# A change to a kernel

A Trainium2 kernel in raw Bass. Each change is traced through the code before it is run; then its result is given, and at the end why.

## The inputs

The reference program's inputs, by name, type and shape:

~~~text
x: float32 [2, 512, 128]
ctx_1024: float32 [2, 32, 128]
mask_BxSxS2_bf0: bool [2, 512, 32]
mask_BxS2_bf0: bool [2, 32]
mask_Bx1xSxS2_if1: int32 [2, 1, 512, 32]
L0_attn_qkv_w: float32 [384, 128]
L0_attn_qkv_b: float32 [384]
L0_attn_proj_w: float32 [128, 128]
L0_attn_proj_b: float32 [128]
L0_xattn_Wq: float32 [128, 128]
L0_xattn_bq: float32 [128]
L0_xattn_Wk: float32 [128, 128]
L0_xattn_bk: float32 [128]
L0_xattn_Wv: float32 [128, 128]
L0_xattn_bv: float32 [128]
L0_xattn_Wo: float32 [128, 128]
L0_xattn_bo: float32 [128]
L0_ffn_w1: float32 [512, 128]
L0_ffn_b1: float32 [512]
L0_ffn_w2: float32 [128, 512]
L0_ffn_b2: float32 [128]
L1_attn_Wq: float32 [128, 128]
L1_attn_Wk: float32 [128, 128]
L1_attn_Wv: float32 [128, 128]
L1_attn_Wo: float32 [128, 128]
L1_attn_bo: float32 [128]
L1_xattn_Wv: float32 [128, 128]
L1_xattn_Wk: float32 [128, 128]
L1_xattn_Wq: float32 [128, 128]
L1_xattn_Wo: float32 [128, 128]
L1_xattn_bo: float32 [128]
L1_ffn_W1: float32 [512, 128]
L1_ffn_b1: float32 [512]
L1_ffn_W2: float32 [128, 512]
L1_ffn_b2: float32 [128]
~~~

## The kernel

This version passes the check below. Parts that the changes do not touch are left out, as marked.

~~~python
from contextlib import ExitStack
import numpy as np
import concourse.bass as bass
from concourse import mybir
from concourse.alu_op_type import AluOpType as ALU
F32 = mybir.dt.float32
BF16 = mybir.dt.bfloat16
U8 = mybir.dt.uint8
I32 = mybir.dt.int32
ACT = mybir.ActivationFunctionType
AX = mybir.AxisListType
RMAX = bass.bass_isa.ReduceOp.max
RADD = bass.bass_isa.ReduceOp.add
B, S, D, H, S2, F = 2, 512, 128, 16, 32, 512
HD = D // H
P = 128
NT = B * S // P
TB = S // P
# ... lines 19 to 24 stand in the diff
_c = 0
for _n, _w in (("qkv", 384), ("proj", D), ("xq0", D), ("xk0", D), ("xv0", D), ("xo0", D), ("aq", D), ("ak", D),
# ... lines 27 to 31 left out
C_COLS = 4 + FC
R_AT = {}
_c = 0
for _n, _w in (("qkv_b", 384), ("xbv", D), ("res0", D), ("res1", D), ("res2", D), ("res3", D), ("res4", D), ("res5", D), ("g_b1", F)):
    R_AT[_n] = (_c, _c + _w)
    _c += _w
# ... lines 38 to 44 stand in the diff
K_COLS = _c
def constants():
    k = np.zeros((P, K_COLS), np.float32)
    p = np.arange(P)
    def put(name, a):
        k[:, K_AT[name][0]:K_AT[name][1]] = a.reshape(P, -1)
# ... lines 51 to 63 stand in the diff
    for j in range(4):
        v[:, j, :D] = (p[None, :] // HD == 4 * j + p[:, None] // S2)
        v[:, j, D:] = (np.arange(H)[None, :] == 4 * j + p[:, None] // S2)
# ... lines 67 to 72 stand in the diff
ITEMS = ([(1, 0, h) for h in range(H)] + [(p, b, h) for h in range(H) for p, b in ((2, 0), (1, 1))]
         + [(2, 1, h) for h in range(H)])
def build(nc, x, xT, wT, cols, rows, consts, ctxT, w1, w2, g1, g2, m0, m1, out):
    ctx = ExitStack()
    with ctx:
        def sb(name, shape, dt=F32):
            return ctx.enter_context(nc.sbuf_tensor(name, shape, dt))
        names = {}
        def sem(name):
            if name not in names:
# ... lines 83 to 88 stand in the diff
        C = sb("C", [P, C_COLS])
        R = sb("R", [P, R_COLS])
        K = sb("K", [P, K_COLS])
        XT = [sb(f"XT{i}", [P, T]) for i in range(2)]
        X = [sb(f"X{i}", [P, NT, D]) for i in range(2)]
# ... lines 94 to 96 left out
        mv = sb("mv", [P, NT, 2])
        rstd = sb("rstd", [P, NT])
        half = sb("half", [P, NT])
        varp = sb("varp", [P, NT])
        ATT = sb("ATT", [P, NT, D])
        ATTT = sb("ATTT", [P, T])
        identB = sb("identB", [P, P], BF16)
        causalB = sb("causalB", [P, P], BF16)
        causalTB = sb("causalTB", [P, P], BF16)
        repB = sb("repB", [S2, H * S2], BF16)
# ... lines 107 to 117 stand in the diff
        den = sb("den", [P, B, 2, TB * H])
        sums = sb("sums", [P, B, 2])
# ... lines 120 to 123 left out
        fa = sb("fa", [P, B, TB * H])
# ... lines 125 to 135 left out
        mpad = mwords[:, :].bitcast(U8)[:, T:T + B]
        padf = sb("padf", [S2, B])
        mraw1 = sb("mraw1", [S2, T], I32)
# ... lines 139 to 158 stand in the diff
        gsum = sb("gsum", [P, 2])
# ... lines 160 to 169 stand in the diff
        sc1 = sb("sc1", [P, FC])
        isc1 = sb("isc1", [P, FC])
# ... lines 172 to 179 left out
        def k(name):
            return K[:, K_AT[name][0]:K_AT[name][1]]
        def tile(t, n=P):
            return slice(t * n, (t + 1) * n)
        def heads(a):
            return a.unsqueeze(2).to_broadcast([P, a.shape[1], HD])
        def split(a, n):
            return a.rearrange("p (a b) -> p a b", b=n)
        block = ctx.enter_context(nc.Block())
        @block.sync
        def _(sp):
            sp.dma_start(XT[0][:, :], xT).then_inc(sem("xT_loaded"), 16)
            sp.dma_start(w("qkv"), wT[:, 0:384]).then_inc(sem("qkv_loaded"), 16)
            sp.dma_start(C[:, :], cols).then_inc(sem("cols_loaded"), 16)
            sp.dma_start(R[:, :], rows.partition_broadcast(P)).then_inc(sem("rows_loaded"), 16)
            sp.dma_start(K[:, :], consts).then_inc(sem("consts_loaded"), 16)
            sp.dma_start(X[0][:, :, :], x.rearrange("b (t p) d -> p (b t) d", p=P)).then_inc(sem("x_loaded"), 16)
            sp.dma_start(W[:, 384:W_COLS], wT[:, 384:W_COLS]).then_inc(sem("w_loaded"), 16)
            sp.dma_start(CT[:, :], ctxT).then_inc(sem("ctx_loaded"), 16)
            sp.dma_start(mwords[:, :], m0).then_inc(sem("m0_loaded"), 16)
            sp.dma_start(mraw1[:, :], m1).then_inc(sem("m1_loaded"), 16)
            for n, a in (("w1n", w1), ("w2n", w2), ("g1n", g1), ("g2n", g2)):
# ... lines 202 to 208 stand in the diff
        def _(pool):
            chain = [0]
            def step(ins):
                chain[0] += 1
                ins.then_inc(sem("pool_step"), 1)
# ... lines 214 to 220 stand in the diff
            nc.gpsimd.tensor_copy(identB[:, :], k("ident")).then_inc(sem("identB_ready"), 1)
            nc.gpsimd.tensor_copy(causalB[:, :], k("causal"))
            nc.gpsimd.tensor_copy(causalTB[:, :], k("causalT")).then_inc(sem("causal_ready"), 1)
            nc.gpsimd.tensor_copy(repB[:, :], k("rep")[0:S2, :]).then_inc(sem("rep_ready"), 1)
            pool.wait_ge(sem("rows_loaded"), 16)
            pool.wait_ge(sem("x_loaded"), 16)
            nc.gpsimd.tensor_tensor(XB[:, :, :], X[0][:, :, :], row("res0").unsqueeze(1).to_broadcast([P, NT, D]),
                                    ALU.add).then_inc(sem("xb_ready"), 1)
# ... lines 229 to 235 left out
            for b in range(B):
                sl = slice(b * S, (b + 1) * S)
                step(nc.gpsimd.tensor_scalar(mf[:, sl], mraw0[:, sl], padf[:, b:b + 1], NEG, ALU.add, ALU.mult))
            step(nc.gpsimd.tensor_copy(MB[:, 0, :], mf[:, :]))
            step(nc.gpsimd.tensor_scalar(mf[:, :], mraw1[:, :], 0.0, -1e20, ALU.is_equal, ALU.mult))
# ... lines 241 to 251 stand in the diff
            pool.wait_ge(sem("half_set"), 1)
            ln_pool(0)
# ... lines 254 to 256 left out
                nc.gpsimd.partition_all_reduce(gall[:, n:n + 1], gsum[:, n:n + 1], P, RADD).then_inc(sem("gall_ready"), 1)
            pool.wait_ge(sem("xmax_ready"), 1)
# ... lines 259 to 293 stand in the diff
                nc.scalar.activation(xk[:, n, :], ps[:, 7, n * 64:n * 64 + 64], ACT.Identity,
                                     bias=C[:, 3:4] if n == 0 else 0.0).then_inc(sem("xk_ready"), 1)
# ... lines 296 to 301 left out
            for b in range(B):
                act.wait_ge(sem("qkv_biased"), TB * (b + 1))
                sl = QKV[:, b * TB:(b + 1) * TB, 0:2 * D]
                nc.scalar.activation(sl, sl, ACT.Sigmoid).then_inc(sem("fqk_tok"), 1)
            act.wait_ge(sem("eps_set"), 1)
            for b in range(B):
                act.wait_ge(sem("con_psum"), b + 1)
                nc.scalar.activation(fa[:, b, :], ps[:, b, 0:TB * H], ACT.Sigmoid,
                                     bias=eps1[:, 0:1]).then_inc(sem("alloc_ready"), 1)
# ... lines 311 to 318 left out
            for n in range(FC * B):
                j, b = n // B, n % B
                act.wait_ge(sem("fh_psum"), n + 1)
                nc.scalar.activation(HH[:, j * T + b * S:j * T + (b + 1) * S], bank(n % 4), ACT.Relu,
# ... lines 323 to 336 stand in the diff
                    at = 3 * (n % 2)
                    nc.scalar.activation(PE_[:, done % 2, :], ps[:, at:at + 3, :].rearrange("p a b -> p (a b)")[:, 0:HEADW],
                                         ACT.Exp, scale=SCALE).then_inc(sem("aexp_ready"), 1)
# ... lines 340 to 345 left out
            nc.scalar.copy(XQT[:, :], bank(4).bitcast(BF16)).then_inc(sem("gxT_ready"), 1)
            for t in range(NT + 1):
                if t < NT:
                    act.wait_ge(sem("gh_biased"), t + 1)
                    sl = HH[:, t * F:(t + 1) * F]
                    nc.scalar.activation(sl, sl, ACT.Gelu).then_inc(sem("gh_ready"), 1)
                if t >= 1:
# ... lines 353 to 356 left out
                    nc.scalar.copy(HQT[:, u % 2, :], bank(4 + u % 2).bitcast(BF16)[:, 0:F]).then_inc(sem("ghT_ready"), 1)
        @block.vector
        def _(dve):
            chain = [0]
            def step(ins):
                chain[0] += 1
                ins.then_inc(sem("dve_step"), 1)
                dve.wait_ge(sem("dve_step"), chain[0])
            def layer_norm(l, residual):
                dst = X[(l + 1) % 2]
                for b in range(B):
                    for t in range(b * TB, (b + 1) * TB):
                        residual(t)
# ... lines 370 to 407 stand in the diff
                    step(nc.vector.tensor_reduce(wam[:, at:at + FC], split(WN[n][:, :], D), AX.X, ALU.max,
                                                 apply_absolute_value=True))
                    c = FC
# ... lines 411 to 415 left out
                for j in range(c):
                    sl = slice(j * F // c, (j + 1) * F // c)
                    step(nc.vector.tensor_scalar(wtmp[:, sl], WN[n][:, sl], winv[:, at + j:at + j + 1], ROUND, ALU.mult, ALU.add))
                nc.vector.tensor_scalar(WQ[n][:, :], wtmp[:, :], ROUND, None, ALU.subtract).then_inc(sem(n + "_quantised"), 1)
# ... lines 420 to 427 left out
            for n in range(2):
                for b in range(B):
                    dve.wait_ge(sem("xv_psum"), 2 * B)
                    src = ps[:, 6, tile(2 * n + b)]
# ... lines 432 to 439 left out
            for t in range(NT):
                dve.wait_ge(sem("qkv_psum"), t + 1)
                nc.vector.tensor_tensor(QKV[:, t, :], ps[:, 4 + t % 4, 0:3 * D], row("qkv_b"), ALU.add).then_inc(sem("qkv_biased"), 1)
            for b in range(B):
                dve.wait_ge(sem("fqk_ready"), b + 1)
                sl = slice(b * S, (b + 1) * S)
                nc.vector.tensor_scalar(QE[:, sl], QT[:, sl], 1e-6, None, ALU.add)
                nc.vector.tensor_scalar(KE[:, sl], KT[:, sl], 1e-6, None, ALU.add)
                nc.vector.tensor_scalar(wden[:, b, 0, :], k("head16"), ksum[:, b:b + 1], None, ALU.mult)
                step(nc.vector.tensor_scalar(wden[:, b, 1, :], k("head16"), qsum[:, b:b + 1], None, ALU.mult))
                nc.vector.scalar_tensor_tensor(wden[:, b, :, :], k("head16").unsqueeze(1).to_broadcast([P, 2, H]), 1e-6,
                                               wden[:, b, :, :], ALU.mult, ALU.add).then_inc(sem("wden_ready"), 1)
# ... lines 452 to 458 left out
                    step(nc.vector.tensor_tensor(wcon[:, b, a, :], ps[:, 2 + b, tile(a, H)], k("head16"), ALU.mult))
                    step(nc.vector.tensor_reduce(sums[:, b, a:a + 1], wcon[:, b, a, :], AX.X, ALU.add))
                    step(nc.vector.tensor_scalar(sums[:, b, a:a + 1], sums[:, b, a:a + 1], 1e-6, None, ALU.add))
                    last = nc.vector.tensor_scalar(wcon[:, b, a, :], k("head16"), sums[:, b, a:a + 1], None, ALU.mult)
# ... lines 463 to 475 left out
            for b in range(B):
                dve.wait_ge(sem("kv_psum"), b + 1)
                nc.vector.tensor_tensor(kvm[:, b, :], ps[:, 4 + b, 0:D], k("headblk"), ALU.mult).then_inc(sem("kvm_ready"), 1)
                step(nc.vector.reciprocal(zr[:, b, :], ps[:, 4 + b, D:D + H]))
                dve.wait_ge(sem("alloc_ready"), b + 1)
                step(nc.vector.scalar_tensor_tensor(fa[:, b, :], fa[:, b, :], float(S), den[:, b, 0, :], ALU.mult, ALU.mult))
                step(nc.vector.tensor_tensor(split(fa[:, b, :], H), split(fa[:, b, :], H),
                                             zr[:, b, :].unsqueeze(1).to_broadcast([P, TB, H]), ALU.mult))
# ... lines 484 to 490 stand in the diff
            quantise_int8("w1n", True, 0)
            quantise_int8("w2n", False, FC)
            for n, g in enumerate(("g1n", "g2n")):
# ... lines 494 to 496 left out
            for n, g in enumerate(("g1n", "g2n")):
# ... lines 498 to 501 left out
                step(nc.vector.tensor_scalar(wtmp[:, :], wtmp[:, :], -1.0, ROUND, ALU.max, ALU.add))
                step(nc.vector.tensor_scalar(WQ[g][:, :], wtmp[:, :], ROUND, None, ALU.subtract))
                nc.vector.tensor_copy(WQ[g][:, 0:2], WQ[g][:, 0:2]).then_inc(sem(g + "_quantised"), 1)
# ... lines 505 to 517 stand in the diff
            step(nc.vector.reciprocal(isc1[:, :], sc1[:, :]))
            step(nc.vector.tensor_tensor(bq1[:, :], C[:, 4:4 + FC], isc1[:, :], ALU.mult))
            step(nc.vector.tensor_scalar(bq1[:, :], bq1[:, :], ROUND, ROUND, ALU.add, ALU.subtract))
# ... lines 521 to 531 left out
            for j in range(FC):
                sl = slice(j * T, (j + 1) * T)
                step(nc.vector.tensor_scalar(HH[:, sl], HH[:, sl], fs[:, 7:8], ROUND, ALU.mult, ALU.add))
                nc.vector.tensor_scalar(HQ[:, sl], HH[:, sl], ROUND, 255.0, ALU.subtract, ALU.min).then_inc(sem("hq_ready"), 1)
# ... lines 536 to 539 left out
            step(nc.vector.tensor_scalar(brow[:, :], brow[:, :], ROUND, ROUND, ALU.add, ALU.subtract))
# ... lines 541 to 579 stand in the diff
            cross(4, 1)
            layer_norm(4, attn_residual(4, 4))
# ... lines 582 to 588 stand in the diff
            step(nc.vector.tensor_scalar(tsc[:, 0, :], tsc[:, 0, :], ws[:, 5:6], None, ALU.mult))
            for t in range(NT):
                last = nc.vector.tensor_scalar(xqf[:, tile(t)], X[1][:, t, :], tsc[:, 1, t:t + 1], ROUND, ALU.mult, ALU.add)
            step(last)
            nc.vector.tensor_scalar(XQ[:, :], xqf[:, :], ROUND, 127.0, ALU.subtract, ALU.min).then_inc(sem("gx_ready"), 1)
            for t in range(NT + 1):
                if t < NT:
                    dve.wait_ge(sem("gh_psum"), t + 1)
                    nc.vector.scalar_tensor_tensor(HH[:, t * F:(t + 1) * F], bank(t % 4), tsc[:, 0, t:t + 1], row("g_b1"),
                                                   ALU.mult, ALU.add).then_inc(sem("gh_biased"), 1)
# ... lines 599 to 616 left out
        def _(pe):
            mm = nc.tensor.matmul
            def project(dst, name, src, b):
# ... lines 620 to 669 stand in the diff
                mm(ps[:, 7, n * 64:n * 64 + 64], w(f"xk{n}"), CT[:, :], start=True, stop=True).then_inc(sem("xk_psum"), 1)
# ... lines 671 to 683 left out
            for t in range(NT):
                if t >= 4:
                    pe.wait_ge(sem("qkv_biased"), t - 3)
                mm(ps[:, 4 + t % 4, 0:3 * D], XT[0][:, tile(t)], w("qkv"), start=True, stop=True).then_inc(sem("qkv_psum"), 1)
# ... lines 688 to 710 left out
            pe.wait_ge(sem("qkv_biased"), NT)
# ... lines 712 to 734 left out
            for n, g in enumerate(("w1n", "w2n", "g1n", "g2n")):
                pe.wait_ge(sem(g + "_quantised"), 1)
                for j in range(FC):
                    last = nc.tensor.transpose(bank(n).bitcast(BF16)[:, tile(j)], WQ[g][:, tile(j)], identB[:, :])
                last.then_inc(sem("wT_psum"), 1)
            pe.wait_ge(sem("wT_ready"), 4)
            pe.wait_ge(sem("xq_ready"), 1)
            for n in range(FC * B):
                j, b = n // B, n % B
                if n >= 4:
                    pe.wait_ge(sem("fh_ready"), n - 3)
                mm(bank(n % 4), WQT["w1n"][:, tile(j)], XQT[:, b * S:(b + 1) * S], start=True, stop=True).then_inc(sem("fh_psum"), 1)
            mm(ps[:, 4, 0:D], ws[:, FC:FC + 1].to_broadcast([P, P]), k("ident"), start=True, stop=True).then_inc(sem("srow_psum"), 1)
            pe.wait_ge(sem("hq_ready"), FC)
            for b in range(B):
                for i in range(TB):
                    t = b * TB + i
# ... lines 752 to 768 stand in the diff
            count = {1: 0, 2: 0}
            freed = []
            pending = []
            def weigh(b, h, c):
                pe.wait_ge(sem("aexp_ready"), c + 1)
                for i in range(TB):
                    o = ps[:, 6 + i // 2, ((i % 2) * H + h) * (HD + 1):((i % 2) * H + h + 1) * (HD + 1)]
                    for kt in range(i + 1):
                        at = COL2[kt] + (i - kt) * P
                        last = mm(o, PE_[:, c % 2, at:at + P], VA[:, b * TB + kt, h, :], start=(kt == 0), stop=(kt == i))
                last.then_inc(sem("pv_done"), 1)
            for n, (pas, b, h) in enumerate(ITEMS):
                if pas == 2 and h == 0:
# ... lines 782 to 812 stand in the diff
                freed.append(("max_ready" if pas == 1 else "aexp_ready", count[pas]))
# ... lines 814 to 828 left out
            for t in range(NT + 2):
                if t < NT:
                    if t >= 4:
                        pe.wait_ge(sem("gh_biased"), t - 3)
                    mm(bank(t % 4), XQT[:, tile(t)], WQT["g1n"][:, :], start=True, stop=True).then_inc(sem("gh_psum"), 1)
# ... lines 834 to 846 left out
                        last = mm(bank(6 + u // TB)[:, tile(u % TB)], HQT[:, u % 2, tile(j)], WQT["g2n"][:, tile(j)],
                                  start=(j == 0), stop=(j == FC - 1))
# ... lines 849 to 883 left out
~~~

## The check

Each version is built for the chip and then run in the instruction-level simulator with its race detector on. The run must end, and the outputs must be finite and agree with the reference within bounds. A version can fail by a data race, a semaphore race, a deadlock, NaN or inf, wrong values, a read of memory that it has not written, or a refusal by the build. The simulator fills memory that was never written with NaN and refuses most reads of bytes that still belong to an earlier tile.

## Change 1, to the kernel above

~~~diff
--- before.py
+++ after.py
@@ -19,6 +19,7 @@
 T = B * S
 FC = F // P
 SCALE = 1.0 / float(np.sqrt(HD))
+ATTN = {0: 0, 1: 1, 3: 2, 4: 3}
 ROUND = 1.5 * 2.0 ** 23
 NEG = -1e30
 W_AT = {}
@@ -38,7 +39,7 @@
 R_COLS = _c
 K_AT = {}
 _c = 0
-for _n, _w in (("ident", P), ("headblk", P), ("head16", H), ("group", 4), ("causal", P), ("causalT", P), ("sel", 4 * P),
+for _n, _w in (("ident", P), ("headblk", P), ("head16", H), ("pairmask", 2), ("causal", P), ("causalT", P),
                ("blkK", H * S2), ("blkV", 4 * (D + H)), ("rep", H * S2)):
     K_AT[_n] = (_c, _c + _w)
     _c += _w
@@ -51,13 +52,10 @@
     put("ident", np.eye(P))
     put("headblk", (p[:, None] // HD == p[None, :] // HD))
     put("head16", (p[:, None] // HD == np.arange(H)[None, :]))
-    put("group", (p[:, None] // HD % 4 == np.arange(4)[None, :]))
+    put("pairmask", (p[:, None] // HD % 2 == np.arange(2)[None, :])
+        & ((p[:, None] < 16 * PRODUCTS) | ((p[:, None] // 16 == PRODUCTS) & (p[:, None] % HD < 3))))
     put("causal", np.where(p[None, :] > p[:, None], NEG, 0.0))
     put("causalT", np.where(p[:, None] > p[None, :], NEG, 0.0))
-    sel = np.zeros((P, 4, P))
-    for g in range(4):
-        sel[g::32, g, :] = 1.0
-    put("sel", sel)
     hk = np.arange(H * S2)
     put("blkK", (p[:, None] // HD == hk[None, :] // S2))
     v = np.zeros((P, 4, D + H))
@@ -67,6 +65,11 @@
     put("blkV", v)
     put("rep", np.where(p[:, None] < S2, p[:, None] == hk[None, :] % S2, 0.0))
     return k
+PRODUCTS = 6
+STACKS = ((0, 3, 0, 0), (3, 2, 0, 1), (5, 1, 0, 2))
+PAIRS = H // 2
+ROWS1 = 16 * PRODUCTS
+ROWS2 = ROWS1 + 16
 COL1 = {3: 0, 2: 512, 0: 896, 1: 1024}
 COL2 = {0: 0, 1: 512, 3: 896, 2: 1024}
 HEADW = 1280
@@ -83,6 +86,7 @@
                 names[name] = ctx.enter_context(nc.semaphore(name))
             return names[name]
         ps = ctx.enter_context(nc.psum_tensor("ps", [P, 8, 512], F32))
+        bounce = nc.dram_tensor("bounce", (2, B, P, 3, S), BF16, kind="Internal").ap()
         def bank(n):
             return ps[:, n, :]
         W = sb("W", [P, W_COLS])
@@ -107,11 +111,25 @@
         eps1 = sb("eps1", [P, 1])
         HH = sb("HH", [P, FC * T])
         QKV = HH[:, 0:NT * 3 * D].rearrange("p (t c) -> p t c", t=NT)
-        KG = HH[:, :].rearrange("p (g n) -> p g n", g=4)
+        KS = HH[:, :].bitcast(BF16).rearrange("p (h n) -> p h n", h=PAIRS)
+        scratch = sb("scratch", [P, 3 * T])
+        KT, QE, KE = (scratch[:, i * T:(i + 1) * T] for i in range(3))
+        SS = scratch[:, 0:T].rearrange("p (a h k) -> p a h k", a=2, h=H)
+        PP = scratch[:, T:2 * T].rearrange("p (a n) -> p a n", a=2)
+        PT = scratch[:, 2 * T:3 * T].rearrange("p (a n) -> p a n", a=2)
+        parts = scratch[:, :].bitcast(BF16).rearrange("p (a c n) -> p a c n", a=2, c=3)
+        QC, KC = parts[:, 0], parts[:, 1]
+        KUall = [sb(f"KU{u}", [P, PAIRS * T], BF16) for u in range(2)]
+        KU = [a[:, :].rearrange("p (h n) -> p h n", h=PAIRS) for a in KUall]
+        HQ = KUall[0][:, 0:FC * T]
+        XQ = KUall[0][:, 4 * T:5 * T]
+        XQT = KUall[0][:, 5 * T:6 * T]
+        xqf = KUall[0][:, 6 * T:8 * T].bitcast(F32)
+        WNAMES = ("w1n", "w2n", "g1n", "g2n")
+        WN = {n: KUall[1][:, 2 * F * i:2 * F * (i + 1)].bitcast(F32) for i, n in enumerate(WNAMES)}
+        WQ = {n: KUall[1][:, F * (8 + i):F * (9 + i)] for i, n in enumerate(WNAMES)}
+        wtmp = KUall[1][:, 12 * F:14 * F].bitcast(F32)
         QT = sb("QT", [P, T])
-        KT = sb("KT", [P, T])
-        QE = sb("QE", [P, T])
-        KE = sb("KE", [P, T])
         qsum = sb("qsum", [P, B])
         ksum = sb("ksum", [P, B])
         wden = sb("wden", [P, B, 2, H])
@@ -139,20 +157,17 @@
         mf = sb("mf", [S2, T])
         MB = sb("MB", [S2, 2, T], BF16)
         xmax = sb("xmax", [P, NT, H])
-        SS = sb("SS", [P, 2, H, S2])
-        PP = sb("PP", [P, 2, H * S2])
-        PT = sb("PT", [P, 2, H * S2])
         xz = sb("xz", [P, 2, H])
         xv = sb("xv", [P, 2, H])
         VA = sb("VA", [P, NT, H, HD + 1])
-        negm = sb("negm", [P, NT, P])
-        negmT = sb("negmT", [P, T])
+        rest = sb("rest", [P, 2, S])
+        QS = sb("QS", [P, PAIRS, T], BF16)
+        negm = sb("negm", [P, NT, H])
+        nrest = sb("nrest", [P, 2, TB * H])
+        NS = sb("NS", [P, NT, H, HD], BF16)
         PE_ = sb("PE_", [P, 2, HEADW])
         rz = sb("rz", [P, TB * H])
-        WN = {n: sb(n, [P, F]) for n in ("w1n", "w2n", "g1n", "g2n")}
-        WQ = {n: sb(n + "q", [P, F], BF16) for n in WN}
         WQT = {n: sb(n + "t", [P, F], BF16) for n in WN}
-        wtmp = sb("wtmp", [P, F])
         wam = sb("wam", [P, 8])
         ws = sb("ws", [P, 8])
         winv = sb("winv", [P, 8])
@@ -160,10 +175,6 @@
         gall = sb("gall", [P, 2])
         fs = sb("fs", [P, 16])
         fall = sb("fall", [P, 2])
-        xqf = sb("xqf", [P, T])
-        XQ = sb("XQ", [P, T], BF16)
-        XQT = sb("XQT", [P, T], BF16)
-        HQ = sb("HQ", [P, FC * T], BF16)
         HQT = sb("HQT", [P, 2, F], BF16)
         hmax = sb("hmax", [P, 8])
         bq1 = sb("bq1", [P, FC])
@@ -202,7 +213,21 @@
                 src = a.rearrange("(j p) d -> p j d", p=P) if a.shape[0] == F else a
                 dst = split(WN[n][:, :], D) if a.shape[0] == F else WN[n][:, :]
                 sp.dma_start(dst, src).then_inc(sem(n + "_loaded"), 16)
-            sp.wait_ge(sem("ln5_applied"), NT)
+            sp.wait_ge(sem("ks_ones"), 1)
+            for b in range(B):
+                sl = slice(b * S, (b + 1) * S)
+                for n, (name, src, dst) in enumerate((("q", QC, QS), ("k", KC, KS))):
+                    sp.wait_ge(sem(f"{name}_split"), b + 1)
+                    sp.dma_start(bounce[n, b, :, :, :], src[:, :, sl]).then_inc(sem(f"{name}_out{b}"), 16)
+                for n, (name, src, dst) in enumerate((("q", QC, QS), ("k", KC, KS))):
+                    sp.wait_ge(sem(f"{name}_out{b}"), 16)
+                    stored = bounce[n, b, :, :, :].rearrange("(h r) c n -> c r h n", r=16)
+                    for at, count, part_q, part_k in STACKS:
+                        for i in range(count):
+                            part = part_q + i if n == 0 else part_k
+                            sp.dma_start(dst[16 * (at + i):16 * (at + i) + 16, :, sl], stored[part, :, :, :]
+                                         ).then_inc(sem(f"{name}_stacked{b}"), 16)
+            sp.wait_ge(sem("ln_applied"), NT * 5 + NT)
             sp.dma_start(out.rearrange("b (t p) d -> p (b t) d", p=P), X[0][:, :, :]).then_inc(sem("stored"), 16)
             sp.wait_ge(sem("stored"), 16)
         @block.gpsimd
@@ -214,7 +239,7 @@
                 pool.wait_ge(sem("pool_step"), chain[0])
             nc.gpsimd.memset(half[:, :], -0.5).then_inc(sem("half_set"), 1)
             nc.gpsimd.memset(ones[:, :], 1.0).then_inc(sem("ones_set"), 1)
-            nc.gpsimd.memset(negm[:, :, :], 0.0).then_inc(sem("negm_cleared"), 1)
+            nc.gpsimd.memset(NS[:, :, :, :], 0.0).then_inc(sem("ns_cleared"), 1)
             nc.gpsimd.memset(eps1[:, :], 1e-6).then_inc(sem("eps_set"), 1)
             nc.gpsimd.memset(VA[:, :, :, HD:HD + 1], 1.0).then_inc(sem("va_ones"), 1)
             pool.wait_ge(sem("consts_loaded"), 16)
@@ -241,11 +266,11 @@
             nc.gpsimd.tensor_copy(MB[:, 1, :], mf[:, :]).then_inc(sem("masks_ready"), 1)
             def ln_pool(l):
                 for b in range(B):
-                    pool.wait_ge(sem(f"ln{l}_var"), b + 1)
+                    pool.wait_ge(sem("ln_var"), B * l + b + 1)
                     sl = slice(b * TB, (b + 1) * TB)
-                    nc.gpsimd.tensor_tensor(rstd[:, sl], varp[:, sl], half[:, sl], ALU.pow).then_inc(sem(f"ln{l}_rstd"), 1)
+                    nc.gpsimd.tensor_tensor(rstd[:, sl], varp[:, sl], half[:, sl], ALU.pow).then_inc(sem("ln_rstd"), 1)
                 if l in (0, 2, 3, 4):
-                    pool.wait_ge(sem(f"ln{l}_applied"), NT)
+                    pool.wait_ge(sem("ln_applied"), NT * l + NT)
                     nc.gpsimd.tensor_tensor(XB[:, :, :], X[(l + 1) % 2][:, :, :],
                                             row(f"res{l + 1}").unsqueeze(1).to_broadcast([P, NT, D]),
                                             ALU.add).then_inc(sem("xb_ready"), 1)
@@ -259,35 +284,37 @@
             nc.gpsimd.partition_all_reduce(fall[:, 0:1], fs[:, 0:1], P, RMAX).then_inc(sem("xall_ready"), 1)
             pool.wait_ge(sem("hmax_ready"), 1)
             nc.gpsimd.partition_all_reduce(fall[:, 1:2], fs[:, 1:2], P, RMAX).then_inc(sem("hall_ready"), 1)
+            pool.wait_ge(sem("hq_ready"), FC)
+            nc.gpsimd.memset(KS[96:P, :, :], 1.0).then_inc(sem("ks_ones"), 1)
             for l in range(2, 6):
                 ln_pool(l)
         @block.scalar
         def _(act):
             def xt_copy(l):
                 for b in range(B):
-                    act.wait_ge(sem(f"xT{l}_psum"), b + 1)
-                    nc.scalar.copy(XT[l % 2][:, b * S:(b + 1) * S], bank(4 + b)).then_inc(sem(f"xT{l}_ready"), 1)
+                    act.wait_ge(sem("xT_psum"), B * (l - 1) + b + 1)
+                    nc.scalar.copy(XT[l % 2][:, b * S:(b + 1) * S], bank(4 + b)).then_inc(sem("xT_ready"), 1)
             def att_copy(l):
                 for b in range(B):
-                    act.wait_ge(sem(f"attT{l}_psum"), b + 1)
-                    nc.scalar.copy(ATTT[:, b * S:(b + 1) * S], bank(4 + b)).then_inc(sem(f"attT{l}_ready"), 1)
+                    act.wait_ge(sem("attT_psum"), B * ATTN[l] + b + 1)
+                    nc.scalar.copy(ATTT[:, b * S:(b + 1) * S], bank(4 + b)).then_inc(sem("attT_ready"), 1)
             def cross(l, n):
                 if n == 0:
                     pass
                 for b in range(B):
-                    act.wait_ge(sem(f"xq{n}_psum"), b + 1)
+                    act.wait_ge(sem("xq_psum"), B * n + b + 1)
                     nc.scalar.activation(QT[:, b * S:(b + 1) * S], bank(b), ACT.Identity,
-                                         bias=C[:, 2:3] if n == 0 else 0.0).then_inc(sem(f"xq{n}_ready"), 1)
+                                         bias=C[:, 2:3] if n == 0 else 0.0).then_inc(sem("xq_ready"), 1)
                 for t in range(NT):
-                    act.wait_ge(sem(f"xs{n}_shifted"), t + 1)
+                    act.wait_ge(sem("xs_shifted"), NT * n + t + 1)
                     if t >= 2:
-                        act.wait_ge(sem(f"xp{n}_transposed"), t - 1)
+                        act.wait_ge(sem("xp_transposed"), NT * n + t - 1)
                     nc.scalar.activation(PP[:, t % 2, :], SS[:, t % 2, :, :].rearrange("p h k -> p (h k)"), ACT.Exp,
-                                         scale=SCALE).then_inc(sem(f"xp{n}_ready"), 1)
-                    act.wait_ge(sem(f"xp{n}_transposed"), t + 1)
+                                         scale=SCALE).then_inc(sem("xp_ready"), 1)
+                    act.wait_ge(sem("xp_transposed"), NT * n + t + 1)
                     if t >= 2:
-                        act.wait_ge(sem(f"xo{n}_psum"), t - 1)
-                    nc.scalar.copy(PT[:, t % 2, :], bank(2 + t % 2)).then_inc(sem(f"xpT{n}_ready"), 1)
+                        act.wait_ge(sem("xo_psum"), NT * n + t - 1)
+                    nc.scalar.copy(PT[:, t % 2, :], bank(2 + t % 2)).then_inc(sem("xpT_ready"), 1)
             act.wait_ge(sem("cols_loaded"), 16)
             for n in range(2):
                 act.wait_ge(sem("xk_psum"), 2)
@@ -323,14 +350,22 @@
                                      bias=bq1[:, j:j + 1], scale=sc1[:, j:j + 1]).then_inc(sem("fh_ready"), 1)
             xt_copy(3)
             for b in range(B):
-                act.wait_ge(sem("aq_psum"), b + 1)
-                nc.scalar.copy(QT[:, b * S:(b + 1) * S], bank(b)).then_inc(sem("aq_ready"), 1)
+                sl = slice(b * S, (b + 1) * S)
+                for n, (name, C3) in enumerate((("q", QC), ("k", KC))):
+                    act.wait_ge(sem(f"a{name}_psum"), b + 1)
+                    nc.scalar.copy(C3[:, 0, sl], bank(2 * n + b)).then_inc(sem(f"{name}_high"), 1)
+                for n, (name, C3) in enumerate((("q", QC), ("k", KC))):
+                    act.wait_ge(sem(f"{name}_rest"), b + 1)
+                    nc.scalar.copy(C3[:, 1, sl], rest[:, n, :]).then_inc(sem(f"{name}_middle"), 1)
             done = 0
             for n, (pas, b, h) in enumerate(ITEMS):
                 if pas == 2:
                     if h == 0:
-                        act.wait_ge(sem("negm_psum"), b + 1)
-                        nc.scalar.copy(negmT[:, b * S:(b + 1) * S], bank(6)).then_inc(sem("negmT_ready"), 1)
+                        for t in range(b * TB, (b + 1) * TB):
+                            act.wait_ge(sem("negm_psum"), t + 1)
+                            nc.scalar.copy(QS[ROWS1:ROWS2, :, tile(t)],
+                                           split(bank(6 + t % 2).bitcast(BF16), P)[ROWS1:ROWS2, :, :]
+                                           ).then_inc(sem("negmT_ready"), 1)
                     act.wait_ge(sem("sT_psum"), done + 1)
                     if done >= 2:
                         act.wait_ge(sem("pv_done"), done - 1)
@@ -370,38 +405,38 @@
                         step(nc.vector.bn_stats(stats[:, t, :], RES[:, t, :]))
                         step(nc.vector.bn_aggr(mv[:, t, :], stats[:, t, :]))
                     sl = slice(b * TB, (b + 1) * TB)
-                    nc.vector.tensor_scalar(varp[:, sl], mv[:, sl, 1], 1e-5, None, ALU.add).then_inc(sem(f"ln{l}_var"), 1)
-                for b in range(B):
-                    dve.wait_ge(sem(f"ln{l}_rstd"), b + 1)
+                    nc.vector.tensor_scalar(varp[:, sl], mv[:, sl, 1], 1e-5, None, ALU.add).then_inc(sem("ln_var"), 1)
+                for b in range(B):
+                    dve.wait_ge(sem("ln_rstd"), B * l + b + 1)
                     for t in range(b * TB, (b + 1) * TB):
                         nc.vector.tensor_scalar(dst[:, t, :], RES[:, t, :], mv[:, t, 0:1], rstd[:, t:t + 1],
-                                                ALU.subtract, ALU.mult).then_inc(sem(f"ln{l}_applied"), 1)
+                                                ALU.subtract, ALU.mult).then_inc(sem("ln_applied"), 1)
             def attn_residual(l, xb):
                 def residual(t):
-                    dve.wait_ge(sem(f"y{l}_psum"), t // TB + 1)
+                    dve.wait_ge(sem("y_psum"), B * l + t // TB + 1)
                     dve.wait_ge(sem("xb_ready"), xb)
                     step(nc.vector.tensor_tensor(RES[:, t, :], ps[:, 6 + t // TB, tile(t % TB)], XB[:, t, :], ALU.add))
                 return residual
             def cross(l, n):
                 for t in range(NT + 1):
                     if t < NT:
-                        dve.wait_ge(sem(f"xs{n}_psum"), t + 1)
+                        dve.wait_ge(sem("xs_psum"), NT * n + t + 1)
                         s3 = split(bank(t % 2), S2)
                         step(nc.vector.tensor_reduce(xmax[:, t, :], s3, AX.X, ALU.max))
                         if t >= 2:
-                            dve.wait_ge(sem(f"xp{n}_ready"), t - 1)
+                            dve.wait_ge(sem("xp_ready"), NT * n + t - 1)
                         nc.vector.tensor_tensor(SS[:, t % 2, :, :], s3, xmax[:, t, :].unsqueeze(2).to_broadcast([P, H, S2]),
-                                                ALU.subtract).then_inc(sem(f"xs{n}_shifted"), 1)
+                                                ALU.subtract).then_inc(sem("xs_shifted"), 1)
                     if t >= 1:
                         u = t - 1
-                        dve.wait_ge(sem(f"xo{n}_psum"), u + 1)
+                        dve.wait_ge(sem("xo_psum"), NT * n + u + 1)
                         o = bank(6 + u % 2)
                         step(nc.vector.reciprocal(xz[:, u % 2, :], o[:, D:D + H]))
                         if n == 0:
                             step(nc.vector.tensor_scalar(xv[:, u % 2, :], xmax[:, u, :], NEG / 2, None, ALU.is_gt))
                             step(nc.vector.tensor_tensor(xz[:, u % 2, :], xz[:, u % 2, :], xv[:, u % 2, :], ALU.mult))
                         nc.vector.tensor_tensor(split(ATT[:, u, :], HD), split(o[:, 0:D], HD), heads(xz[:, u % 2, :]),
-                                                ALU.mult).then_inc(sem(f"att{l}_ready"), 1)
+                                                ALU.mult).then_inc(sem("att_ready"), 1)
             def quantise_int8(n, by_chunk, at):
                 dve.wait_ge(sem(n + "_loaded"), 16)
                 if by_chunk:
@@ -484,7 +519,7 @@
             for b in range(B):
                 dve.wait_ge(sem("fo_psum"), b + 1)
                 nc.vector.tensor_tensor(ATT[:, b * TB:(b + 1) * TB, :].rearrange("p t (h d) -> p (t h) d", d=HD),
-                                        split(bank(b), HD), heads(fa[:, b, :]), ALU.mult).then_inc(sem("att0_ready"), TB)
+                                        split(bank(b), HD), heads(fa[:, b, :]), ALU.mult).then_inc(sem("att_ready"), TB)
             layer_norm(0, attn_residual(0, 1))
             cross(1, 0)
             layer_norm(1, attn_residual(1, 2))
@@ -505,13 +540,13 @@
             for n, g in enumerate(("w1n", "w2n", "g1n", "g2n")):
                 dve.wait_ge(sem("wT_psum"), n + 1)
                 nc.vector.tensor_copy(WQT[g][:, :], bank(n).bitcast(BF16)[:, 0:F]).then_inc(sem("wT_ready"), 1)
-            dve.wait_ge(sem("ln1_applied"), NT)
+            dve.wait_ge(sem("ln_applied"), NT * 1 + NT)
             step(nc.vector.tensor_reduce(fs[:, 0:1], X[0][:, :, :], AX.XY, ALU.max))
             nc.vector.tensor_copy(fs[:, 2:3], fs[:, 0:1]).then_inc(sem("xmax_ready"), 1)
             dve.wait_ge(sem("xall_ready"), 1)
             step(nc.vector.tensor_scalar(fs[:, 4:5], fall[:, 0:1], 1e-8, 1.0 / 255.0, ALU.max, ALU.mult))
             step(nc.vector.reciprocal(fs[:, 5:6], fs[:, 4:5]))
-            dve.wait_ge(sem("xT2_ready"), 2)
+            dve.wait_ge(sem("xT_ready"), B * 1 + 2)
             step(nc.vector.tensor_scalar(xqf[:, :], XT[0][:, :], fs[:, 5:6], 0.0, ALU.mult, ALU.max))
             nc.vector.tensor_scalar(XQT[:, :], xqf[:, :], ROUND, ROUND, ALU.add, ALU.subtract).then_inc(sem("xq_ready"), 1)
             step(nc.vector.tensor_scalar(sc1[:, :], ws[:, 0:FC], fs[:, 4:5], None, ALU.mult))
@@ -541,39 +576,64 @@
             step(nc.vector.tensor_tensor(brow[:, :], brow[:, :], srow[:, :], ALU.mult))
             step(nc.vector.tensor_tensor(XB[:, :, :], X[0][:, :, :], brow[:, :].unsqueeze(1).to_broadcast([P, NT, D]), ALU.add))
             def ffn_residual(t):
-                dve.wait_ge(sem("y2_psum"), t // TB + 1)
+                dve.wait_ge(sem("y_psum"), B * 2 + t // TB + 1)
                 step(nc.vector.tensor_tensor(RES[:, t, :], ps[:, 6 + t // TB, tile(t % TB)], srow[:, :], ALU.mult))
                 step(nc.vector.tensor_tensor(RES[:, t, :], RES[:, t, :], XB[:, t, :], ALU.add))
             layer_norm(2, ffn_residual)
             for b in range(B):
-                dve.wait_ge(sem("ak_psum"), b + 1)
-                for g in range(4):
-                    last = nc.vector.tensor_scalar(KG[:, g, b * S:(b + 1) * S], bank(2 + b), k("group")[:, g:g + 1], None, ALU.mult)
-                last.then_inc(sem("kg_ready"), 1)
+                sl = slice(b * S, (b + 1) * S)
+                for n, (name, C3) in enumerate((("q", QC), ("k", KC))):
+                    dve.wait_ge(sem(f"{name}_high"), b + 1)
+                    if b:
+                        dve.wait_ge(sem(f"{name}_split"), b)
+                    nc.vector.tensor_tensor(rest[:, n, :], bank(2 * n + b), C3[:, 0, sl], ALU.subtract
+                                            ).then_inc(sem(f"{name}_rest"), 1)
+                for n, (name, C3) in enumerate((("q", QC), ("k", KC))):
+                    dve.wait_ge(sem(f"{name}_middle"), b + 1)
+                    dve.wait_ge(sem(f"{name}_rest"), b + 1)
+                    nc.vector.tensor_tensor(C3[:, 2, sl], rest[:, n, :], C3[:, 1, sl], ALU.subtract
+                                            ).then_inc(sem(f"{name}_split"), 1)
             for b in range(B):
                 dve.wait_ge(sem("av_psum"), b + 1)
                 nc.vector.tensor_copy(VA[:, b * TB:(b + 1) * TB, :, 0:HD].rearrange("p t h d -> p (t h) d"),
                                       split(bank(6 + b), HD)).then_inc(sem("va_ready"), 1)
-            dve.wait_ge(sem("negm_cleared"), 1)
+            for b in range(B):
+                sl = slice(b * S, (b + 1) * S)
+                dve.wait_ge(sem(f"k_stacked{b}"), 16 * PRODUCTS)
+                if b == 0:
+                    dve.wait_ge(sem("ks_ones"), 1)
+                for u in range(2):
+                    nc.vector.tensor_scalar(KU[u][:, :, sl], KS[:, :, sl], k("pairmask")[:, u:u + 1], None, ALU.mult
+                                            ).then_inc(sem("ku_ready"), 1)
+            dve.wait_ge(sem("ns_cleared"), 1)
             done = 0
+            def split_maxima(b):
+                dve.wait_ge(sem("max_ready"), H * (b + 1))
+                m = negm[:, b * TB:(b + 1) * TB, :].rearrange("p t h -> p (t h)")
+                parts = [NS[:, b * TB:(b + 1) * TB, :, c].rearrange("p t h -> p (t h)") for c in range(3)]
+                step(nc.vector.tensor_copy(parts[0], m))
+                step(nc.vector.tensor_tensor(nrest[:, 0, :], m, parts[0], ALU.subtract))
+                step(nc.vector.tensor_copy(parts[1], nrest[:, 0, :]))
+                nc.vector.tensor_tensor(parts[2], nrest[:, 0, :], parts[1], ALU.subtract).then_inc(sem("ns_ready"), 1)
             def pv_out(b):
                 dve.wait_ge(sem("pv_done"), H * (b + 1))
                 for i in range(TB):
                     o = ps[:, 6 + i // 2, (i % 2) * H * (HD + 1):(i % 2 + 1) * H * (HD + 1)].rearrange("p (h e) -> p h e", e=HD + 1)
                     step(nc.vector.reciprocal(rz[:, tile(i, H)], o[:, :, HD]))
                     nc.vector.tensor_tensor(split(ATT[:, b * TB + i, :], HD), o[:, :, 0:HD], heads(rz[:, tile(i, H)]),
-                                            ALU.mult).then_inc(sem("att3_ready"), 1)
+                                            ALU.mult).then_inc(sem("att_ready"), 1)
             for n, (pas, b, h) in enumerate(ITEMS):
                 if pas == 1:
                     dve.wait_ge(sem("s_psum"), done + 1)
                     at = 3 * (n % 2)
                     flat = ps[:, at:at + 3, :].rearrange("p a b -> p (a b)")
-                    c = 32 * (h // 4) + h % 4
                     for i in range(TB):
-                        last = nc.vector.tensor_reduce(negm[:, b * TB + i, c:c + 1], flat[:, COL1[i]:COL1[i] + P * (i + 1)],
+                        last = nc.vector.tensor_reduce(negm[:, b * TB + i, h:h + 1], flat[:, COL1[i]:COL1[i] + P * (i + 1)],
                                                        AX.X, ALU.max, negate=True)
                     last.then_inc(sem("max_ready"), 1)
                     done += 1
+                    if h == H - 1:
+                        split_maxima(b)
             pv_out(0)
             pv_out(1)
             layer_norm(3, attn_residual(3, 3))
@@ -582,7 +642,7 @@
             def token_scales(amax, a, ws_at):
                 n = amax.shape[1]
                 return n
-            dve.wait_ge(sem("ln4_applied"), NT)
+            dve.wait_ge(sem("ln_applied"), NT * 4 + NT)
             step(nc.vector.tensor_reduce(tsc[:, 0, :], X[1][:, :, :], AX.X, ALU.max, apply_absolute_value=True))
             step(nc.vector.tensor_scalar(tsc[:, 0, :], tsc[:, 0, :], 1e-5, 1.0 / 127.0, ALU.max, ALU.mult))
             step(nc.vector.reciprocal(tsc[:, 1, :], tsc[:, 0, :]))
@@ -620,50 +680,50 @@
                 return mm(dst, w(name), src[:, b * S:(b + 1) * S], start=True, stop=True)
             def attention_tail(l, name):
                 for b in range(B):
-                    pe.wait_ge(sem(f"att{l}_ready"), TB * (b + 1))
+                    pe.wait_ge(sem("att_ready"), NT * ATTN[l] + TB * (b + 1))
                     for i in range(TB):
                         last = nc.tensor.transpose(bank(4 + b)[:, tile(i)], ATT[:, b * TB + i, :], k("ident"))
-                    last.then_inc(sem(f"attT{l}_psum"), 1)
-                for b in range(B):
-                    pe.wait_ge(sem(f"attT{l}_ready"), b + 1)
+                    last.then_inc(sem("attT_psum"), 1)
+                for b in range(B):
+                    pe.wait_ge(sem("attT_ready"), B * ATTN[l] + b + 1)
                     for i in range(TB):
                         last = mm(bank(6 + b)[:, tile(i)], ATTT[:, tile(b * TB + i)], w(name), start=True, stop=True)
-                    last.then_inc(sem(f"y{l}_psum"), 1)
+                    last.then_inc(sem("y_psum"), 1)
             def transpose_x(l):
                 for b in range(B):
-                    pe.wait_ge(sem(f"ln{l - 1}_applied"), TB * (b + 1))
+                    pe.wait_ge(sem("ln_applied"), NT * (l - 1) + TB * (b + 1))
                     for i in range(TB):
                         last = nc.tensor.transpose(bank(4 + b)[:, tile(i)], X[l % 2][:, b * TB + i, :], k("ident"))
-                    last.then_inc(sem(f"xT{l}_psum"), 1)
+                    last.then_inc(sem("xT_psum"), 1)
             def cross(l, n):
                 for b in range(B):
-                    pe.wait_ge(sem(f"xT{l}_ready"), b + 1)
-                    project(bank(b), f"xq{n}", XT[l % 2], b).then_inc(sem(f"xq{n}_psum"), 1)
-                pe.wait_ge(sem(f"xq{n}_ready"), B)
+                    pe.wait_ge(sem("xT_ready"), B * (l - 1) + b + 1)
+                    project(bank(b), f"xq{n}", XT[l % 2], b).then_inc(sem("xq_psum"), 1)
+                pe.wait_ge(sem("xq_ready"), B * n + B)
                 for t in range(NT + 2):
                     if t < NT:
                         if t >= 2:
-                            pe.wait_ge(sem(f"xs{n}_shifted"), t - 1)
+                            pe.wait_ge(sem("xs_shifted"), NT * n + t - 1)
                         mm(bank(t % 2), QT[:, tile(t)], KB[:, n, t // TB, :, :].rearrange("p h k -> p (h k)"),
                            start=True, stop=False)
-                        mm(bank(t % 2), MB[:, n, tile(t)], repB[:, :], start=False, stop=True).then_inc(sem(f"xs{n}_psum"), 1)
+                        mm(bank(t % 2), MB[:, n, tile(t)], repB[:, :], start=False, stop=True).then_inc(sem("xs_psum"), 1)
                     if 1 <= t <= NT:
                         u = t - 1
-                        pe.wait_ge(sem(f"xp{n}_ready"), u + 1)
+                        pe.wait_ge(sem("xp_ready"), NT * n + u + 1)
                         if u >= 2:
-                            pe.wait_ge(sem(f"xpT{n}_ready"), u - 1)
+                            pe.wait_ge(sem("xpT_ready"), NT * n + u - 1)
                         for j in range(4):
                             last = nc.tensor.transpose(bank(2 + u % 2)[:, tile(j)], PP[:, u % 2, tile(j)], k("ident"))
-                        last.then_inc(sem(f"xp{n}_transposed"), 1)
+                        last.then_inc(sem("xp_transposed"), 1)
                     if t >= 2:
                         u = t - 2
-                        pe.wait_ge(sem(f"xpT{n}_ready"), u + 1)
+                        pe.wait_ge(sem("xpT_ready"), NT * n + u + 1)
                         if u >= 2:
-                            pe.wait_ge(sem(f"att{l}_ready"), u - 1)
+                            pe.wait_ge(sem("att_ready"), NT * ATTN[l] + u - 1)
                         for j in range(4):
                             last = mm(bank(6 + u % 2)[:, 0:D + H], PT[:, u % 2, tile(j)], VB[:, n, u // TB, j, :],
                                       start=(j == 0), stop=(j == 3))
-                        last.then_inc(sem(f"xo{n}_psum"), 1)
+                        last.then_inc(sem("xo_psum"), 1)
             pe.wait_ge(sem("w_loaded"), 16)
             pe.wait_ge(sem("ctx_loaded"), 16)
             for n in range(2):
@@ -752,17 +812,17 @@
                     for j in range(FC):
                         last = mm(bank(6 + b)[:, tile(i)], HQ[:, j * T + t * P:j * T + (t + 1) * P], WQT["w2n"][:, tile(j)],
                                   start=(j == 0), stop=(j == FC - 1))
-                last.then_inc(sem("y2_psum"), 1)
+                last.then_inc(sem("y_psum"), 1)
             transpose_x(3)
             for b in range(B):
-                pe.wait_ge(sem("xT3_ready"), b + 1)
+                pe.wait_ge(sem("xT_ready"), B * 2 + b + 1)
                 project(bank(b), "aq", XT[1], b).then_inc(sem("aq_psum"), 1)
                 project(bank(2 + b), "ak", XT[1], b).then_inc(sem("ak_psum"), 1)
                 for i in range(TB):
                     last = mm(bank(6 + b)[:, tile(i)], XT[1][:, tile(b * TB + i)], w("av"), start=True, stop=True)
                 last.then_inc(sem("av_psum"), 1)
-            pe.wait_ge(sem("aq_ready"), B)
-            pe.wait_ge(sem("kg_ready"), B)
+            pe.wait_ge(sem("q_rest"), B)
+            pe.wait_ge(sem("k_rest"), B)
             pe.wait_ge(sem("va_ready"), B)
             pe.wait_ge(sem("va_ones"), 1)
             pe.wait_ge(sem("causal_ready"), 1)
@@ -782,31 +842,36 @@
                     if b == 1:
                         while pending:
                             weigh(*pending.pop(0))
-                    pe.wait_ge(sem("max_ready"), H * (b + 1))
+                    pe.wait_ge(sem("ns_ready"), b + 1)
                     if b == 1:
-                        pe.wait_ge(sem("att3_ready"), TB)
-                    for i in range(TB):
-                        last = nc.tensor.transpose(bank(6)[:, tile(i)], negm[:, b * TB + i, :], k("ident"))
-                    last.then_inc(sem("negm_psum"), 1)
-                    pe.wait_ge(sem("negmT_ready"), b + 1)
+                        pe.wait_ge(sem("att_ready"), NT * 2 + TB)
+                    for t in range(b * TB, (b + 1) * TB):
+                        if t >= b * TB + 2:
+                            pe.wait_ge(sem("negmT_ready"), t - 1)
+                        for r in range(PAIRS):
+                            last = nc.tensor.transpose(split(bank(6 + t % 2).bitcast(BF16), P)[ROWS1:ROWS2, r, :],
+                                                       NS[:, t, 2 * r:2 * r + 2, :].rearrange("p u c -> p (u c)"), identB[:, :])
+                        last.then_inc(sem("negm_psum"), 1)
+                    pe.wait_ge(sem("negmT_ready"), TB * (b + 1))
+                if pas == 1 and h == 0:
+                    pe.wait_ge(sem(f"q_stacked{b}"), 16 * PRODUCTS)
+                    pe.wait_ge(sem("ku_ready"), 2 * (b + 1))
                 if n >= 2:
                     pe.wait_ge(sem(freed[n - 2][0]), freed[n - 2][1])
-                g, j = h % 4, h // 4
-                rows4 = slice(32 * j, 32 * j + 32)
+                r, u = h // 2, h % 2
                 at = 3 * (n % 2)
                 flat = ps[:, at:at + 3, :].rearrange("p a b -> p (a b)")
                 t0 = b * TB
                 for i in ((3, 2, 0, 1) if pas == 1 else (0, 1, 3, 2)):
                     if pas == 1:
                         o = flat[:, COL1[i]:COL1[i] + P * (i + 1)]
-                        mm(o, QT[rows4, tile(t0 + i)], KG[rows4, g, t0 * P:(t0 + i + 1) * P], start=True, stop=True)
+                        mm(o, QS[0:ROWS1, r, tile(t0 + i)], KU[u][0:ROWS1, r, t0 * P:(t0 + i + 1) * P], start=True, stop=True)
                         last = mm(o[:, i * P:(i + 1) * P], identB[:, :], causalB[:, :], start=False, stop=True,
                                   skip_group_check=True)
                     else:
                         o = flat[:, COL2[i]:COL2[i] + P * (TB - i)]
                         q = slice((t0 + i) * P, (t0 + TB) * P)
-                        mm(o, KG[rows4, g, tile(t0 + i)], QT[rows4, q], start=True, stop=False)
-                        mm(o, k("sel")[rows4, tile(g)], negmT[rows4, q], start=False, stop=True)
+                        mm(o, KU[u][0:ROWS2, r, tile(t0 + i)], QS[0:ROWS2, r, q], start=True, stop=True)
                         last = mm(o[:, 0:P], identB[:, :], causalTB[:, :], start=False, stop=True, skip_group_check=True)
                 last.then_inc(sem("s_psum" if pas == 1 else "sT_psum"), 1)
                 count[pas] += 1
~~~

### Trace

1. The diff, hunk by hunk.
   - `ATTN` maps layers 0, 1, 3, 4 to 0..3.
   - Constants: `group` and `sel` go, `pairmask` (2 columns) comes. `PRODUCTS`, `STACKS`, `PAIRS`, `ROWS1` = 96 and `ROWS2` = 112 are added.
   - `bounce` is a DRAM tensor (2, B, P, 3, S) in BF16.
   - `KS` views `HH`. `scratch` holds `KT, QE, KE`, `SS, PP, PT` and `parts`. `KUall` holds `HQ, XQ, XQT, xqf, WN, WQ, wtmp`.
   - New `rest`, `QS`, `nrest` and `NS`; `negm` shrinks.
   - Sync: stores to and loads from `bounce`, and a final wait at 48 on `ln_applied`.
   - Pool: `NS` clear, `KS[96:P]` memset, merged layer-norm counters.
   - Scalar, vector and tensor: per-layer semaphores merge into `xT_*`, `attT_*`, `xq_*`, `xs_*`, `xp_*`, `xpT_ready`, `xo_psum`, `att_ready`, `y_psum` and `ln_*`. The causal layer uses three-part splits on banks 0..7.

2. Do the views fit? `HH` has 4096 fp32 columns, so 8192 BF16, which is 8 × 1024 for `KS`. `scratch` has 3072 fp32, 6144 BF16, which is 2 × 3 × 1024. `KUall[0]` is 8192 wide: `HQ` 0:4096, `XQ` to 5120, `XQT` to 6144, `xqf` to 8192. In `KUall[1]`, `WN` ends at 4096, `WQ` at 6144, `wtmp` at 7168. All indices close.

3. Do the stacked DMAs produce the right rows? `(h r) c n -> c r h n` with r = 16 gives [16, 8, 512] per part, matching `dst[16*k:16*k+16, :, sl]`. `STACKS` issues 3 + 2 + 1 = 6 DMAs per name and batch, so 6 × 16 = 96 = `16 * PRODUCTS`. Each semaphore carries one batch, and the wait is for the full total. The Trainium skill's DMA page says that only the full increment means that the data landed, and 96 asks for exactly that. Product pairs are (0,0), (1,0), (2,0), (0,1), (1,1), (0,2).

4. Is `KS` free when written? Pool waits `hq_ready` for 4, which follows the last vector read of `HH`, then memsets partitions 96..127 and raises `ks_ones`. Sync waits on it before any stacking DMA, and the vector engine waits before reading for `KU`. This closes.

5. Does `rest` get overwritten early? For b = 1 the vector engine waits `q_split` at 1. That split came after `q_middle` at 1, which ends the scalar read. `C3[:, 2]` waits for both `_middle` and `_rest`. Banks 0..3 are reused by the tensor engine only after `q_rest` and `k_rest` reach 2. Closed.

6. Transposes of `NS`: each takes [128, 16] and writes 16 partitions from 96, 128 BF16 columns, in bank 6 + t % 2. The third trip (t = 2) waits `negmT_ready` at 1; t = 4 begins batch 1 and follows `negmT_ready` at 4. Partition 96 is a legal column-tile start. Closed.

7. Merged counters, by hand. `ln_applied`: 8 per layer from the vector engine alone; layer 4 ends at 40, and layer 5 at 48 = `NT * 5 + NT`. `att_ready`: layer 0 adds 4 + 4, so layer 1 starts at 8, layer 3 at 16, layer 4 at 24, as `ATTN` says. `y_psum` adds two per layer, in order. `xT_ready`: layers 1, 2, 3 start at 0, 2, 4. These agree.

8. Does a merged name meet a name already in use? `f"xq{n}_ready"` became `xq_ready`. The scalar engine's `cross` now raises `sem("xq_ready")` twice for n = 0, and the tensor engine waits `B * n + B` = 2.
   The int8 feed-forward already uses the same string: `nc.vector.tensor_scalar(XQT[:, :], xqf[:, :], ROUND, ROUND, ALU.add, ALU.subtract).then_inc(sem("xq_ready"), 1)`, with `pe.wait_ge(sem("xq_ready"), 1)` on the tensor engine. `sem(name)` returns one semaphore per string, so the two uses share a counter.

9. Run the values. After `cross(1, 0)` the counter is 2. The tensor engine then reaches the feed-forward, where `wT_ready` at 4 passes after the vector engine's last `WQT` copy, and `xq_ready` at 1 passes at once because the value is already 2. The next instruction is `mm(bank(n % 4), WQT["w1n"][:, tile(j)], XQT[:, b * S:(b + 1) * S], ...)`.
   After the same copy the vector engine still has the maximum over `X[0]`, a wait for `xall_ready` from Pool, two `fs` steps, the wait for `xT_ready` at 4, `xqf`, and only then `XQT`. Nothing else between `wT_ready` and the first `fh_psum` holds the tensor engine.

10. Does another wait order that read after the write? For n < 4 the loop has none; from n = 4 on it waits `fh_ready`, which follows the scalar engine, too late for the first four matmuls. So the tensor read and the vector write of `XQT` are unordered. On this schedule the bytes at columns 5120:6144 of `KUall[0]` have no earlier writer in the printed lines, so the read is also one of memory that the kernel has not written.

11. The second cross: the scalar engine raises the counter from 3 to 4 with its first `QT` copy, and the tensor engine waits `B * 1 + B` = 4. That wait passes with the copy for batch 1 still open. It is the same cause, met later.

12. Forecast. Views, stacking counts, splits and most merged counters hold. The shared `xq_ready` does not: the first feed-forward matmuls read `XQT` with no ordering against the vector write. Since the counter values are themselves deterministic (the wait at 1 is met by earlier, ordered increments), the plain description is an unordered pair of accesses, which the race detector should name. NaN from unwritten bytes or a semaphore report are the nearest alternatives.

Verdict before the run: it fails with a data race (chance of passing: 4 in 100).

### Result

The version read memory that it had not written, or went out of bounds.

~~~text
RuntimeError: Attempt to read data for sbuf tensor KU0 (id: 30) accessed memory that's uninitialized
~~~

## Trying a fix

Steps 8 to 10 found this: `KU0`, the tensor named in the message, is `KUall[0]`, whose columns 5120:6144 are `XQT`. The cross layer's counts already satisfy `pe.wait_ge(sem("xq_ready"), 1)`, so the feed-forward matmul reads unwritten bytes. Its handshake needs a name of its own, which also cures step 11.

~~~diff
--- before.py
+++ after.py
@@ -549,5 +549,5 @@
             dve.wait_ge(sem("xT_ready"), B * 1 + 2)
             step(nc.vector.tensor_scalar(xqf[:, :], XT[0][:, :], fs[:, 5:6], 0.0, ALU.mult, ALU.max))
-            nc.vector.tensor_scalar(XQT[:, :], xqf[:, :], ROUND, ROUND, ALU.add, ALU.subtract).then_inc(sem("xq_ready"), 1)
+            nc.vector.tensor_scalar(XQT[:, :], xqf[:, :], ROUND, ROUND, ALU.add, ALU.subtract).then_inc(sem("ffn_xq_ready"), 1)
             step(nc.vector.tensor_scalar(sc1[:, :], ws[:, 0:FC], fs[:, 4:5], None, ALU.mult))
             step(nc.vector.reciprocal(isc1[:, :], sc1[:, :]))
@@ -799,5 +799,5 @@
                 last.then_inc(sem("wT_psum"), 1)
             pe.wait_ge(sem("wT_ready"), 4)
-            pe.wait_ge(sem("xq_ready"), 1)
+            pe.wait_ge(sem("ffn_xq_ready"), 1)
             for n in range(FC * B):
                 j, b = n // B, n % B
~~~

The new counter rises once, with the vector write of `XQT`, so the first feed-forward matmul must follow it. `xq_ready` then counts only the `QT` copies, 2 and 4, as `B * n + B` expects. The patch adds one semaphore to a set that the merges made smaller. The remaining risk is a second fault in the later attention code, which the run never reached; its views, stacking counts and bank reuse appear ordered in the printed lines. Chance of passing: 86 in 100.

The patched version failed with a data race.

~~~text
RaceCondition: Serialization hazard (Pool instruction with Q7 core 0 writing SBUF partitions 96-111 then Pool instruction with Q7 core 6 writing SBUF partitions 96-111): the earlier instruction is Pool instruction #34 and engine Pool is only synchronized with Pool instructions through #33 when the current instruction issues; two Q7 cores both reading, or both writing, the same 16 SBUF partitions at the same time can corrupt data and hang the Pool engine (seen on trn2 hardware). Make the Pool engine wait for the earlier instruction's completion before it issues the current one.
Earlier instruction:
I-157 :  PL Memset wait:S[hq_ready]>=4 out=[dt.bfloat16@HH_set+786432:[[8192, 32], [1, 8192]]] mode=Const constant=16256  update:S[ks_ones]++1
Current instruction:
[cut]
~~~

### A second try, on top of the first

The first fault is gone: the run gets past the feed-forward read of `KU0`, and a fault that it hid now shows. The message names Pool's memset of `HH`, Pool instruction #34, as the earlier one; the text of the current one is cut. The line that change 1 added, `memset(KS[96:P, :, :], 1.0)`, starts at partition 96, so core 0 writes partitions 96-111. The next Pool instruction is `ln_pool(2)`'s `pow` into `rstd`, which starts at partition 0, so core 6 writes 96-111. Its wait on `ln_var` does not cover the memset, and Pool knows its own work only through #33. A repair can make Pool wait for `ks_ones`, which the memset raises. Before the memset, `hq_ready` already follows `hall_ready`; no other printed Pool compute operand starts past partition 0.

~~~diff
--- before.py
+++ after.py
@@ -287,4 +287,5 @@
             pool.wait_ge(sem("hq_ready"), FC)
             nc.gpsimd.memset(KS[96:P, :, :], 1.0).then_inc(sem("ks_ones"), 1)
+            pool.wait_ge(sem("ks_ones"), 1)
             for l in range(2, 6):
                 ln_pool(l)
~~~

The memset must complete before Pool issues the `pow`, so the two cores no longer meet on partitions 96-111. The wait cannot deadlock: the memset depends only on `hq_ready`, and the count of one is final. No later printed Pool operand starts off partition 0. What remains is the attention code after this point, where the stacked copies, the `NS` transposes and the accuracy of the split products have not yet been run to the end. Chance of passing: 84 in 100.

The patched version passed the check.

The run confirms both repairs under the check, though the patched version was not run on a chip. Each supplies a missing order, so the patch cures both faults and keeps the whole change. It gives up only the overlap of the Q7 cores between the memset and the next Pool instruction. The printed lines show no other place to mend; the wait on `ks_ones` was tested only together with the new counter. The second try's statement that `hq_ready` follows `hall_ready` rests on vector lines that are left out; the message's "through #33" agrees with it.

## Why change 1 failed

By the code's `sem(name)`, one string is one semaphore, and a wait for a count cannot tell producers apart. Before, `xq0_ready` and `xq1_ready` kept the cross apart. Pool's queue order does not hold its Q7 cores together, as the Trainium skill's GPSIMD page says; the printed Pool operands all started at partition 0, so each core kept its partitions. On trn2 both faults are real: the matmul could take stale bytes.

The trace in hindsight. Steps 8 to 10 reached the first fault, and step 10 noted that the bytes have no earlier writer. Step 12 still forecast a data race and left the unwritten bytes as an alternative. It assumed without checking that the unordered pair is reported first. The wait was satisfied long before, while the write stood behind `xall_ready` and further vector steps, so the read of unwritten bytes was likely to come first.

The count in step 11 holds: with three increments before the second cross, its wait at 4 passes one copy early. The counter of its own for `XQT` removes that too.

Step 4 closed `KS` on `ks_ones` for sync and vector but never looked at Pool, which raised it and ran on. The memset starts at partition 96 and the next Pool instruction at 0, so different cores serve the same partitions. The first try's run showed that this fault is real and separate, and step 12's "Views, stacking counts, splits and most merged counters hold" had not tested it.

To carry over. When per-layer semaphore names are merged into one string, search the whole kernel for that string already in use and recount every wait; if the early reader is one like this matmul, its buffer has no earlier writer and the read is likely to come before the write, forecast an uninitialized read before a race report.
